# A change to a kernel

A Trainium2 kernel in Tile for eight cores. Each change is traced through the code before it is run; then its result is given, and at the end why.

## The inputs

From the reference program:

~~~python
kernel_name = 'mk_seq_postln_d1_jaxref_r8_fe37eb'
~~~

The reference program's inputs, by name, type and shape, before any split over the cores:

~~~text
L0_attn_hidden_states: bfloat16 [8, 1024, 128]
L0_attn_norm_w: bfloat16 [128]
L0_attn_norm_b: bfloat16 [128]
L0_attn_in_proj_w: bfloat16 [512, 128]
L0_attn_conv_w: bfloat16 [256, 1, 4]
L0_attn_conv_b: bfloat16 [256]
L0_attn_x_proj_w: bfloat16 [96, 256]
L0_attn_dt_proj_w: bfloat16 [256, 64]
L0_attn_dt_proj_b: bfloat16 [256]
L0_attn_A_log: bfloat16 [256, 16]
L0_attn_D: bfloat16 [256]
L0_attn_out_proj_w: bfloat16 [128, 256]
L0_ffn_mix_kernel: bfloat16 [3, 128]
L0_ffn_W1: bfloat16 [9, 128, 32]
L0_ffn_b1: bfloat16 [9, 32]
L0_ffn_W2: bfloat16 [9, 32, 128]
L0_ffn_b2: bfloat16 [9, 128]
L0_ffn_Wo1: bfloat16 [128, 32]
L0_ffn_bo1: bfloat16 [32]
L0_ffn_Wo2: bfloat16 [32, 9]
L0_ffn_bo2: bfloat16 [9]
L0_ffn_gamma: bfloat16 [128]
L0_ffn_beta: bfloat16 [128]
~~~

## The kernel

This version passes the check below. Lines that stand in the diff are not repeated here, as marked.

~~~python
import concourse.bass as bass
import concourse.tile as tile
from concourse import mybir
from concourse.masks import make_identity
F32 = mybir.dt.float32
FR = mybir.dt.float32r
BF = mybir.dt.bfloat16
ACT = mybir.ActivationFunctionType
ALU = mybir.AluOpType
AX = mybir.AxisListType
ENG = mybir.EngineType
B8 = ("core_a", "core_b", "hbm")
# ... lines 13 to 22 stand in the diff
def kernel(tc, ins, outs):
    nc = tc.nc
    g = {k[3:]: v for k, v in ins.items()}
    out = outs[0]
    V, S, G, T = nc.vector, nc.scalar, nc.gpsimd, nc.tensor
    with (
        tc.sbuf_pool(name="const", bufs=1) as cp,
        tc.sbuf_pool(name="work", bufs=1) as wp,
        tc.sbuf_pool(name="ring", bufs=2) as rp,
        tc.psum_pool(name="ps", bufs=1) as pp,
# ... lines 33 to 39 stand in the diff
        wx = cp.tile([96, 2, 128], BF, name="wx")
        wdt = cp.tile([128, 2, 64], BF, name="wdt")
        alog_ = cp.tile([128, 2, DS], BF, name="alog")
        dcol_ = cp.tile([128, 2], BF, name="dcol")
        wo = cp.tile([128, 2, 128], BF, name="wo")
        mk_ = cp.tile([128, 3], BF, name="mk")
        w1 = cp.tile([128, 9, 32], BF, name="w1")
        wo1 = cp.tile([128, 32], BF, name="wo1")
        w2 = cp.tile([99, 3, 128], BF, name="w2")
        wo2b = cp.tile([33, 9], BF, name="wo2b")
        bo1_ = cp.tile([32, 1], BF, name="bo1")
        b1_ = cp.tile([96, 3], BF, name="b1")
        gamb = cp.tile([128, 128], BF, name="gamb")
        betb = cp.tile([128, 128], BF, name="betb")
        idf = cp.tile([128, 128], F32, name="idf")
        idb = cp.tile([128, 128], BF, name="idb")
        mhalf = cp.tile([128, 8], F32, name="mhalf")
        zt = cp.tile([128, 512], F32, name="zt")
        col = cp.tile([128, 16], F32, name="col")
        nw, nb = col[:, 0:1], col[:, 1:2]
        cw = col[:, 2:10].rearrange("p (b k) -> p b k", b=2)
        cb, dtb = col[:, 10:12], col[:, 12:14]
        dcol = col[:, 14:16]
        winT = cp.tile([128, 512], F32, name="winT")
        wxT = cp.tile([128, 2, 96], F32, name="wxT")
        wdT = cp.tile([64, 256], F32, name="wdT")
        Aneg = cp.tile([128, 2, DS], F32, name="Aneg")
        dD = cp.tile([128, 2, 128], F32, name="dD")
        woT = cp.tile([128, 2, 128], FR, name="woT")
        cen2 = cp.tile([128, 128], BF, name="cen2")
        xT = wp.tile([128, 8, 128], BF, name="xT")
        WcT = cp.tile([128, 2, 4, 128], F32, name="WcT")
        w1m = cp.tile([128, 3, 3, 99], FR, name="w1m")
        wo1m = cp.tile([128, 3, 32], FR, name="wo1m")
        wo2 = cp.tile([33, 10], FR, name="wo2")
        pri = cp.tile([128, 9], F32, name="pri")
        idr = cp.tile([128, 128], FR, name="idr")
        rx = cp.tile([128, 384], FR, name="rx")
        rh = cp.tile([99, 3, 384], FR, name="rh")
        b1 = cp.tile([99, 3], F32, name="b1f")
        bo1 = cp.tile([32, 1], F32, name="bo1f")
        mk = cp.tile([128, 3], F32, name="mkf")
        hT = wp.tile([128, 3 + L], F32, name="hT")
# ... lines 83 to 101 stand in the diff
            Q(xb[:, 2:8, :], xsrc[:, 2:8, :])
            Q(w1[:], g["ffn_W1"][:, :, :].rearrange("p d m -> d p m"))
            Q(mk_[:], g["ffn_mix_kernel"][:, :].rearrange("k d -> d k"))
            Q(wo1[:], g["ffn_Wo1"][:, :])
            Q(wo[:], g["attn_out_proj_w"][:, :].rearrange("o (b d) -> o b d", b=2))
        def loads_c():
            for p3 in range(3):
                Q(w2[p3 * 32:(p3 + 1) * 32, :, :], g["ffn_W2"][:, :, :].rearrange("(a q) m d -> q m a d", q=3)[p3])
            Q(w2[96:99, :, :], g["ffn_b2"][:, :].rearrange("(a q) d -> q a d", q=3))
            Q(wo2b[0:32, :], g["ffn_Wo2"][:, :])
            Q(wo2b[32:33, :], g["ffn_bo2"][:].unsqueeze(0))
            Q(bo1_[:], g["ffn_bo1"][:].unsqueeze(1))
# ... lines 114 to 124 stand in the diff
            for b in range(2):
                for k in range(4):
                    wc = rp.tile([128, 128], F32, name="wc", tag="s128", bufs=6)
                    G.tensor_scalar(wc[:], win[:, b, :], cw[:, b, k:k + 1], None, ALU.mult)
                    if k == 0:
                        pt = pm()
                    T.transpose(pt[:, k * 128:(k + 1) * 128], wc[:], idf[:])
                S.copy(WcT[:, b].rearrange("p a b -> p (a b)"), pt[:])
                yield
        def prep2():
            V.tensor_scalar(cen2[:], idf[:], 2.0, -1.0 / 64.0, ALU.mult, ALU.add)
            pt = pm(BF)
            for b in range(2):
                T.transpose(pt[:, b * 128:b * 128 + 128], wo[:, b, :], idb[:])
            sm = rp.tile([128, 2], F32, name="sm")
            V.tensor_reduce(sm[:], pt[:, 0:256].rearrange("p (b m) -> p b m", b=2), AX.X, ALU.add)
            V.tensor_scalar(sm[:], sm[:], 1.0 / 128.0, None, ALU.mult)
            for b in range(2):
                V.tensor_scalar(woT[:, b, :], pt[:, b * 128:(b + 1) * 128], sm[:, b:b + 1], None, ALU.subtract)
            yield
            for h in range(2):
                pt = pm(BF)
                for i in range(4):
                    T.transpose(pt[:, i * 128:(i + 1) * 128], xb[:, h * 4 + i, :], idb[:])
                V.tensor_copy(xT[:, h * 4:h * 4 + 4, :], pt[:].rearrange("p (a b) -> p a b", a=4))
                yield
            V.tensor_copy(mk[:], mk_[:])
            V.tensor_copy(bo1[:], bo1_[:])
            V.memset(b1[:], 1.0)
            V.tensor_copy(b1[0:96, :], b1_[:])
            for k in range(3):
                V.memset(w1m[:, k, :, 96:99].bitcast(F32), 0.0)
                V.tensor_scalar(w1m[:, k, :, 0:96], w1[:].rearrange("d (a q) m -> d a (q m)", a=3), mk[:, k:k + 1], None, ALU.mult)
                V.tensor_scalar(wo1m[:, k, :], wo1[:], mk[:, k:k + 1], None, ALU.mult)
            yield
            V.memset(wo2[:].bitcast(F32), 0.0)
            V.tensor_copy(wo2[:, 0:9], wo2b[:])
            yield
            cen = rp.tile([128, 128], F32, name="cenf", bufs=1)
            V.tensor_scalar(cen[:], idf[:], -1.0 / 128.0, None, ALU.add)
            S.copy(rx[:, 0:128], cen[:])
            V.tensor_tensor(rx[:, 128:256], cen[:], gamb[:], ALU.mult)
            S.copy(rx[:, 256:384], idf[:])
            yield
            sm2 = rp.tile([99, 3], F32, name="sm2", bufs=1)
            V.tensor_reduce(sm2[:], w2[:], AX.X, ALU.add)
            V.tensor_scalar(sm2[:], sm2[:], 1.0 / 128.0, None, ALU.mult)
            V.tensor_tensor(rh[:, :, 0:128], w2[:], sm2[:].unsqueeze(2).broadcast_to([99, 3, 128]), ALU.subtract)
            V.tensor_tensor(rh[:, :, 128:256], rh[:, :, 0:128].bitcast(F32), gamb[0:99, :].unsqueeze(1).broadcast_to([99, 3, 128]), ALU.mult)
            V.memset(rh[0:96, :, 256:384].bitcast(F32), 0.0)
            S.copy(rh[96:99, :, 256:384], betb[96:99, :].unsqueeze(1).broadcast_to([3, 3, 128]))
            yield
        def rstd_of(var, n, tag):
            ve = rp.tile([128, n], F32, name="ve" + tag, tag="ve" + tag)
            V.tensor_scalar(ve[:], var, EPS, None, ALU.add)
            rs = rp.tile([128, n], F32, name="rs" + tag, tag="rs" + tag)
            G.tensor_tensor(rs[:], ve[:], mhalf[:, 0:n], ALU.pow)
            return rs
        def stats(src, n, tag):
            st = rp.tile([128, n, 6], F32, name="st" + tag, tag="st" + tag)
            mv = rp.tile([128, n, 2], F32, name="mv" + tag, tag="mv" + tag)
            for i in range(n):
                V.bn_stats(st[:, i, :], src(i))
                V.bn_aggr(mv[:, i, :], st[:, i, :])
            rs = rstd_of(mv[:, :, 1], n, tag)
            return mv, rs
        def negmean(mv, rs, n, tag):
            nm = rp.tile([128, n], F32, name="nm" + tag, tag="nm" + tag)
            V.scalar_tensor_tensor(nm[:], mv[:, :, 0], -1.0, rs[:], ALU.mult, ALU.mult)
            return nm
        fr = {}
        Bq, Cq = {}, {}
# ... lines 197 to 226 stand in the diff
            nb_c = Lc // 128
            u, dt, w, wT, xd, cd = alloc_front(0)
            make_identity(nc, idf[:])
            V.memset(hT[:, 0:3], 0.0)
# ... lines 231 to 237 stand in the diff
            pt = pm(BF)
            for b in range(4):
                T.transpose(pt[:, b * 128:(b + 1) * 128], win[:, b, :], idb[:])
            S.copy(winT[:], pt[:])
            S.copy(col[:], colb[:])
            nm = negmean(mv, rs, nb_c, "a%d" % nb_c)
            pt = pm()
            for i in range(nb_c):
                xh = rp.tile([128, 128], F32, name="xh", tag="s128", bufs=6)
                V.tensor_scalar(xh[:], xb[:, i, :], rs[:, i:i + 1], nm[:, i:i + 1], ALU.mult, ALU.add)
                T.transpose(pt[:, i * 128:(i + 1) * 128], xh[:], idf[:])
            V.tensor_scalar(hT[:, 3:3 + Lc], pt[:, 0:Lc], nw, nb, ALU.mult, ALU.add)
            S.activation(Aneg[:], alog_[:], ACT.Exp)
            G.tensor_scalar(Aneg[:], Aneg[:], -1.0, None, ALU.mult)
# ... lines 252 to 260 stand in the diff
            for b in range(2):
                pt = pm()
                T.matmul(pt[:, 0:Lc], winT[:, 256 + b * 128:256 + (b + 1) * 128], hT[:, 3:3 + Lc], start=True, stop=True)
                zp.append(pt)
            for b in range(2):
                acc, pt = accs[b]
                for k in range(2, -1, -1):
                    V.scalar_tensor_tensor(acc[:, 3 - k:], pt[:, 0:Lc - 3 + k], cw[:, b, k:k + 1], acc[:, 3 - k:], ALU.mult, ALU.add)
                if b == 0:
                    for bb in range(2):
                        S.activation(sz[:, bb, 0:Lc], zp[bb][:, 0:Lc], ACT.Silu)
                S.activation(u[:, b, 0:Lc], acc[:], ACT.Silu)
            pt = pm(BF)
            for b in range(2):
                T.transpose(pt[:, b * 96:b * 96 + 96], wx[:, b, :], idb[0:96, 0:96])
            V.tensor_copy(wxT[:].rearrange("p a b -> p (a b)"), pt[:, 0:192])
            pt = pm(BF)
            for b in range(2):
                T.transpose(pt[0:64, b * 128:b * 128 + 128], wdt[:, b, :], idb[:])
            V.tensor_copy(wdT[:], pt[0:64, 0:256])
            for b in range(2):
                V.tensor_scalar(dD[:, b, :], idf[:], dcol[:, b:b + 1], None, ALU.mult)
            pt = pm()
            for b in range(2):
                T.matmul(pt[0:96, 0:Lc], wxT[:, b, :], u[:, b, 0:Lc], start=(b == 0), stop=(b == 1))
            V.tensor_copy(xd[0:96, 0:Lc], pt[0:96, 0:Lc])
            Q(cd[:], xd[80:96, 0:Lc])
            fr[0] = (u, dt, wT, None, cd)
            ps = []
            for b in range(2):
# ... lines 291 to 322 stand in the diff
            nb_c = Lc // 128
            b0 = t0 // 128
            cs = slice(t0, t0 + Lc)
            u, dt, w, wT, xd, cd = alloc_front(c)
            tag = "a%d_%d" % (nb_c, c)
            mv, rs = stats(lambda i: xb[:, b0 + i, :], nb_c, tag)
            yield
            nm = negmean(mv, rs, nb_c, tag)
            pt = pm()
            for i in range(nb_c):
                xh = rp.tile([128, 128], F32, name="xh", tag="s128", bufs=6)
                V.tensor_scalar(xh[:], xb[:, b0 + i, :], rs[:, i:i + 1], nm[:, i:i + 1], ALU.mult, ALU.add)
                T.transpose(pt[:, i * 128:(i + 1) * 128], xh[:], idf[:])
                if i % 2 == 1:
# ... lines 337 to 356 stand in the diff
                T.matmul(pt[0:96, 0:Lc], wxT[:, b, :], u[:, b, 0:Lc], start=(b == 0), stop=(b == 1))
            yield
            S.copy(xd[0:96, 0:Lc], pt[0:96, 0:Lc])
# ... lines 360 to 398 stand in the diff
            for i in range(nb_c):
                o = po[:, i * 128:(i + 1) * 128]
                T.matmul(o, xT[:, b0 + i, :], cen2[:], start=True, stop=False)
                for b in range(2):
                    T.matmul(o, yz[:, b, i * 128:(i + 1) * 128], woT[:, b, :], start=False, stop=(b == 1))
            yield
            for i in range(nb_c):
                o = po[:, i * 128:(i + 1) * 128]
                junk = rp.tile([128, 128], F32, name="junk", tag="s128", bufs=6)
                S.activation(junk[:], o, ACT.Square, accum_out=ssq[:, i:i + 1])
                if i % 2 == 1:
                    yield
            V.tensor_scalar(ssq[:], ssq[:], 1.0 / 128.0, EPS, ALU.mult, ALU.add)
            rs = rp.tile([128, nb_c], F32, name="rsb%d" % nb_c)
            G.tensor_tensor(rs[:], ssq[:], mhalf[:, 0:nb_c], ALU.pow)
            yield
            yield
            pt = pm()
            for i in range(nb_c):
                x1 = rp.tile([128, 128], F32, name="x1", tag="s128", bufs=6)
                S.activation(x1[:], po[:, i * 128:(i + 1) * 128], ACT.Copy, scale=rs[:, i:i + 1])
                T.transpose(pt[:, i * 128:(i + 1) * 128], x1[:], idf[:])
            yield
            S.copy(x1T[:, 1 + t0:1 + t0 + Lc], pt[:, 0:Lc])
            yield
        def ffn(blks):
            n = len(blks)
            N = n * 128
            t0 = blks[0] * 128
            pt = pm()
            for k in range(3):
                T.matmul(pt[0:32, 0:N], wo1m[:, k, :], x1T[:, t0 + k:t0 + k + N], start=(k == 0), stop=(k == 2))
            th = rp.tile([33, NFMAX], FR, name="th", bufs=1)
            V.memset(th[32:33, 0:N].bitcast(F32), 1.0)
            yield
            S.activation(th[0:32, 0:N], pt[0:32, 0:N], ACT.Tanh, bias=bo1[:, 0:1])
            ps = pm()
            for i in range(n):
                T.matmul(ps[:, i * 16:i * 16 + 10], th[:, i * 128:(i + 1) * 128], wo2[:], start=True, stop=True)
            yield
            sc = ps[:, 0:n * 16].rearrange("p (i k) -> p i k", k=16)[:, :, 0:9]
            mx = rp.tile([128, 4], F32, name="mx")
            V.tensor_reduce(mx[:, 0:n], sc, AX.X, ALU.max)
            oh = rp.tile([128, 4, 9], F32, name="oh")
            V.tensor_tensor(oh[:, 0:n, :], sc, mx[:, 0:n].unsqueeze(2).broadcast_to([128, n, 9]), ALU.is_equal)
            V.tensor_tensor(oh[:, 0:n, :], oh[:, 0:n, :], pri[:].unsqueeze(1).broadcast_to([128, n, 9]), ALU.mult)
            V.tensor_reduce(mx[:, 0:n], oh[:, 0:n, :], AX.X, ALU.max)
            ohx = rp.tile([128, 3, 3, 99], BF, name="ohx", bufs=1)
            o9 = oh[:, 0:n, :].rearrange("p i (a q) -> p i a q", a=3)
            for i in range(n):
                V.tensor_scalar(ohx[:, i, :, 96:99], o9[:, i], mx[:, i:i + 1], None, ALU.is_equal)
            yield
            for i in range(n):
                S.copy(
                    ohx[:, i, :, 0:96].rearrange("p a (q m) -> p a q m", q=3),
                    ohx[:, i, :, 96:99].unsqueeze(3).broadcast_to([128, 3, 3, 32]),
                )
            yield
            hm = rp.tile([99, 3, NFMAX], FR, name="hm", bufs=1)
            for a in range(3):
                ph = pm()
# ... lines 460 to 466 stand in the diff
                    T.matmul(pk[0:99, i * 128:(i + 1) * 128], ohx[:, i, a, :], idb[:], start=True, stop=True)
# ... lines 468 to 496 stand in the diff
                cc.remote_dma_broadcast_einops(every[:], ob[:], remote_sem=recv, repeat="R p i f -> S p R i f")
                cc.wait_inc(recv, 16, acquire=[every[:]])
            for i in range(n):
                nc.sync.dma_start(out[:, (blks[i]) * 128:(blks[i] + 1) * 128, :].rearrange("r p d -> p r d"), every[:, :, i, :])
            yield
# ... lines 502 to 508 stand in the diff
        bg = []
        posted = {}
        pend = []
        def step(gen):
            try:
                next(gen)
                return True
            except StopIteration:
                return False
        def run_bg(k):
            for _ in range(k):
                while bg:
                    if step(bg[0]):
                        break
                    bg.pop(0)
        def need_front(c):
            while c not in fr:
                if not step(fgen[c]):
                    assert c in fr
        pref = [1]
        def prefetch(limit):
            while pref[0] < min(limit, NCH * 4 - 1):
                gq = pref[0] + 1
                c, q = divmod(gq, 4)
                if c not in fr:
                    return
                bd_dma(c, q)
# ... lines 536 to 560 stand in the diff
            c, n, hc = pend.pop(0)
            t0, Lc = CHUNKS[c]
            if n == 0:
# ... lines 564 to 580 stand in the diff
                bg.insert(0, pgen())
# ... lines 582 to 631 stand in the diff
~~~

## The check

Each version is built for the chip and then run in the instruction-level simulator with its race detector on. The run must end, and the outputs must be finite and agree with the reference within bounds. A version can fail by a data race, a semaphore race, a deadlock, NaN or inf, wrong values, a read of memory that it has not written, or a refusal by the build. The simulator fills memory that was never written with NaN and refuses most reads of bytes that still belong to an earlier tile. Tile gives a tile its slot at its first write; tiles of one tag take their slots in the order in which the code first writes them, while other ready work may be reordered; a deadlock over slots is found when the kernel is built. The race detector takes semaphore waits and drains, with what follows from them, as order. Queue order serves between TensorE's matmuls and transposes, except in the row-tile case below; on another engine it does not order a compute instruction's write after an earlier compute instruction's read, whatever the distance. It also counts as data races, when nothing orders them, two engines on one PSUM bank and 32-partition quadrant, reads included; two matmuls from different row tiles of one tiling mode into one bank and quadrant; and two Pool instructions in which different Q7 cores both read or both write the same 16 partitions, the cores being counted from each operand's start partition. A wait on an engine's compute instruction covers its earlier compute instructions. Most reads of SBUF or PSUM bytes last written under another tensor's name are refused, padding included.

## Change 1, to the kernel above

~~~diff
--- before.py
+++ after.py
@@ -13,10 +13,10 @@
 L = 1024
 DS = 16
 EPS = 1e-5
-CHUNKS = [(0, 256), (256, 512), (768, 256)]
+CHUNKS = [(0, 256), (256, 256), (512, 256), (768, 256)]
 NCH = len(CHUNKS)
-LMAX = 512
-FFN_AFTER = [[[0]], [[1, 2], [3, 4]], [[5, 6, 7]]]
+LMAX = 256
+FFN_AFTER = [[[0]], [[1, 2]], [[3, 4]], [[5, 6, 7]]]
 NFMAX = 384
 def input_shard_spec():
     return {"L0_attn_hidden_states": (B8, None, None)}
@@ -33,7 +33,7 @@
         tc.tile_pool(name="dram", bufs=1, space=bass.MemoryType.DRAM) as dp,
     ):
         def pm(dt=F32):
-            return pp.tile([128, 512], dt, name="m", tag="m", bufs=2)
+            return pp.tile([128, 512], dt, name="m", tag="m", bufs=3)
         xb = cp.tile([128, 8, 128], BF, name="xb")
         win = cp.tile([128, 4, 128], BF, name="win")
         colb = cp.tile([128, 16], BF, name="colb")
@@ -83,19 +83,20 @@
         sz = wp.tile([128, 2, L], F32, name="sz")
         hl = wp.tile([128, DS, 2], F32, name="hl")
         x1T = wp.tile([128, L + 2], FR, name="x1T")
-        bdd = [dp.tile([Lc // 128, 128 * 2050], F32, name="bdd%d" % i) for i, (t0, Lc) in enumerate(CHUNKS[:2])]
+        bdd = dp.tile([2, 128 * 1024 + 256], F32, name="bdd")
         Q = nc.sync.dma_start
         xsrc = g["attn_hidden_states"][0].rearrange("(i p) d -> p i d", p=128)
         def loads_a():
+            P = nc.scalar.dma_start
             Q(xb[:, 0:2, :], xsrc[:, 0:2, :])
-            Q(win[:], g["attn_in_proj_w"][:, :].rearrange("(b p) m -> p b m", p=128))
+            P(win[:], g["attn_in_proj_w"][:, :].rearrange("(b p) m -> p b m", p=128))
             Q(colb[:, 0:1], g["attn_norm_w"][:].unsqueeze(1))
             Q(colb[:, 1:2], g["attn_norm_b"][:].unsqueeze(1))
-            Q(colb[:, 2:10].rearrange("p (b k) -> p b k", b=2), g["attn_conv_w"][:, 0, :].rearrange("(b p) k -> p b k", p=128))
+            P(colb[:, 2:10].rearrange("p (b k) -> p b k", b=2), g["attn_conv_w"][:, 0, :].rearrange("(b p) k -> p b k", p=128))
             Q(colb[:, 10:12], g["attn_conv_b"][:].rearrange("(b p) -> p b", p=128))
-            Q(colb[:, 12:14], g["attn_dt_proj_b"][:].rearrange("(b p) -> p b", p=128))
+            P(colb[:, 12:14], g["attn_dt_proj_b"][:].rearrange("(b p) -> p b", p=128))
             Q(colb[:, 14:16], g["attn_D"][:].rearrange("(b p) -> p b", p=128))
-            Q(wx[:], g["attn_x_proj_w"][:, :].rearrange("o (b d) -> o b d", b=2))
+            P(wx[:], g["attn_x_proj_w"][:, :].rearrange("o (b d) -> o b d", b=2))
             Q(wdt[:], g["attn_dt_proj_w"][:, :].rearrange("(b p) r -> p b r", p=128))
             Q(alog_[:], g["attn_A_log"][:, :].rearrange("(b p) n -> p b n", p=128))
         def loads_b():
@@ -114,11 +115,17 @@
             Q(b1_[:], g["ffn_b1"][:, :].rearrange("(a q) m -> (q m) a", q=3))
             Q(gamb[:], g["ffn_gamma"][:].unsqueeze(0).broadcast_to([128, 128]))
             Q(betb[:], g["ffn_beta"][:].unsqueeze(0).broadcast_to([128, 128]))
-        def zero_bdd(i):
-            for k in range(CHUNKS[i][1] // 128):
+        def zero_bdd():
+            for k in range(2):
                 Q(
-                    bdd[i][k][0:128 * 2048].rearrange("(t a x) -> t a x", t=128, x=512),
-                    zt[:].unsqueeze(1).broadcast_to([128, 4, 512]),
+                    bdd[k][0:128 * 1024].rearrange("(t a x) -> t a x", t=128, x=512),
+                    zt[:].unsqueeze(1).broadcast_to([128, 2, 512]),
+                )
+        def order(ops):
+            for x, y in zip(ops[1:], ops):
+                tc.add_manual_dep(
+                    x.ins, y.ins.name,
+                    mybir.DependencyInfo(mybir.DependencyClass.NoSync, mybir.DependencyReason.DATA), reason="group",
                 )
         def prep1():
             pts = []
@@ -197,30 +204,32 @@
         def bd_dma(c, q):
             t0, Lc = CHUNKS[c]
             nb_c = Lc // 128
-            bd = rp.tile([128, nb_c, 2, 128, 2], FR, name="Bd", tag="Bd", bufs=4)
-            src = bdd[c % 2][:, 0:128 * 2048].rearrange("i (t x) -> t i x", t=128)
-            Q(bd[:].bitcast(F32).rearrange("t i a j r -> t i (a j r)"), src[:, :, q * 512:(q + 1) * 512])
+            bd = rp.tile([128, nb_c, 64, 4], FR, name="Bd", tag="Bd", bufs=6)
+            src = bdd[:, 0:128 * 1024].rearrange("i (t x) -> t i x", t=128)
+            Q(bd[:].bitcast(F32).rearrange("t i j r -> t i (j r)"), src[:, :, q * 256:(q + 1) * 256])
             Bq[c, q] = bd
         def c_dma(c, q):
             t0, Lc = CHUNKS[c]
-            Cb = rp.tile([128, 4, Lc], F32, name="Cb", tag="Cb", bufs=3)
+            Cb = rp.tile([128, 4, Lc], F32, name="Cb", tag="Cb", bufs=6)
             Q(Cb[:], fr[c][4][4 * q:4 * q + 4, :].unsqueeze(0).broadcast_to([128, 4, Lc]))
             Cq[c, q] = Cb
+        def halves(ap, i):
+            return ap.rearrange("p (h i j) -> p i h j", h=2, i=2)[:, i]
         def alloc_front(c):
             u = rp.tile([128, 2, LMAX], F32, name="u")
             dt = rp.tile([128, 2, LMAX], F32, name="dt")
-            w = rp.tile([128, 2, LMAX], F32, name="w", tag="w", bufs=1)
+            w = rp.tile([128, 2, LMAX], F32, name="w", bufs=1)
             wT = rp.tile([128, LMAX // 128, 256], FR, name="wT")
             xd = rp.tile([99, LMAX], F32, name="xd", tag="xd", bufs=1)
             cd = dp.tile([DS, CHUNKS[c][1]], F32, name="cd%d" % c)
             return u, dt, w, wT, xd, cd
-        def diag_write(c, xd, pt, BT):
-            nb_c = CHUNKS[c][1] // 128
-            for i in range(nb_c):
-                Q(
-                    bdd[c % 2][i].rearrange("(t x) -> t x", t=128)[:, 0:2048].rearrange("t (a q) -> t a q", q=256)[:, :, 0:2],
-                    BT[:, i, :].rearrange("t (a r) -> t a r", r=2),
-                )
+        def diag_write(c, BT):
+            for i in range(CHUNKS[c][1] // 128):
+                for hf in range(2):
+                    Q(
+                        bdd[i][hf * 65536:hf * 65536 + 64 * 1028].rearrange("(s x) -> s x", s=64)[:, 0:1024].rearrange("s (a y) -> s a y", y=256)[:, :, 0:4],
+                        BT[hf * 64:(hf + 1) * 64, i, :].rearrange("t (a r) -> t a r", r=4),
+                    )
         def front0():
             c = 0
             t0, Lc = CHUNKS[0]
@@ -231,7 +240,7 @@
             V.memset(zt[:], 0.0)
             G.memset(mhalf[:], -0.5)
             loads_a()
-            zero_bdd(0)
+            zero_bdd()
             loads_b()
             V.tensor_copy(idb[:], idf[:])
             mv, rs = stats(lambda i: xb[:, i, :], nb_c, "a%d" % nb_c)
@@ -252,9 +261,9 @@
             V.tensor_copy(idr[:], idf[:])
             accs = []
             for b in range(2):
-                pt = pp.tile([128, LMAX], F32, name="y%d" % b, tag="y%d" % b, bufs=1)
+                pt = pp.tile([128, LMAX, 4], F32, name="v", tag="v", bufs=2).rearrange("p a b -> p (a b)")
                 T.matmul(pt[:, 0:Lc], winT[:, b * 128:(b + 1) * 128], hT[:, 3:3 + Lc], start=True, stop=True)
-                acc = rp.tile([128, LMAX], F32, name="cacc", tag="dA", bufs=6)[:, 0:Lc]
+                acc = rp.tile([128, LMAX], F32, name="cacc", tag="dA", bufs=14)[:, 0:Lc]
                 S.activation(acc[:], pt[:, 0:Lc], ACT.Identity, scale=cw[:, b, 3:4], bias=cb[:, b:b + 1])
                 accs.append((acc, pt))
             zp = []
@@ -291,32 +300,33 @@
                 pt = pm()
                 T.matmul(pt[:, 0:Lc], wdT[:, b * 128:(b + 1) * 128], xd[0:64, 0:Lc], start=True, stop=True)
                 ps.append(pt)
-            bt = pp.tile([128, LMAX], F32, name="y0", tag="y0", bufs=1)
-            for i in range(nb_c):
-                T.transpose(bt[:, i * 32:(i + 1) * 32], xd[64:96, i * 128:(i + 1) * 128], idf[64:96, 64:96])
+            bt = pm()
+            for i in range(nb_c):
+                T.transpose(bt[:, i * 32:(i + 1) * 32], halves(xd[64:96, :], i), idf[64:96, 64:96])
             BT = rp.tile([128, LMAX // 128, DS], F32, name="BT")
             V.tensor_copy(BT[:, 0:nb_c, :], bt[:, 0:nb_c * 32].rearrange("p (i k) -> p i k", k=32)[:, :, 0:DS])
-            diag_write(0, xd, None, BT)
-            bd = rp.tile([128, nb_c, 2, 128, 2], FR, name="Bd", tag="Bd", bufs=4)
+            diag_write(0, BT)
+            bd = rp.tile([128, nb_c, 64, 4], FR, name="Bd", tag="Bd", bufs=6)
             Bq[0, 0] = bd
             for i in range(nb_c):
-                V.tensor_tensor(
-                    bd[:, i],
-                    idf[:].unsqueeze(1).unsqueeze(3).broadcast_to([128, 2, 128, 2]),
-                    BT[:, i, 0:4].rearrange("p (a r) -> p a r", r=2).unsqueeze(2).broadcast_to([128, 2, 128, 2]),
-                    ALU.mult,
-                )
+                for hf in range(2):
+                    hs_ = slice(hf * 64, hf * 64 + 64)
+                    V.tensor_tensor(
+                        bd[hs_, i],
+                        idf[hs_, hf * 64:hf * 64 + 64].unsqueeze(2).broadcast_to([64, 64, 4]),
+                        BT[hs_, i, 0:4].unsqueeze(1).broadcast_to([64, 64, 4]),
+                        ALU.mult,
+                    )
             c_dma(0, 0)
             for b in range(2):
                 S.activation(dt[:, b, 0:Lc], ps[b][:, 0:Lc], ACT.Softplus, bias=dtb[:, b:b + 1])
                 V.tensor_tensor(w[:, b, 0:Lc], dt[:, b, 0:Lc], u[:, b, 0:Lc], ALU.mult)
                 pt = pm()
                 for i in range(nb_c):
-                    T.transpose(pt[:, i * 128:(i + 1) * 128], w[:, b, i * 128:(i + 1) * 128], idf[:])
+                    T.transpose(pt[:, i * 128:(i + 1) * 128], halves(w[:, b, :], i), idf[:])
                 V.tensor_copy(wT[:, 0:nb_c, b * 128:(b + 1) * 128], pt[:, 0:Lc].rearrange("p (a b) -> p a b", b=128))
             bd_dma(0, 1)
             c_dma(0, 1)
-            zero_bdd(1)
             loads_c()
         def front(c):
             t0, Lc = CHUNKS[c]
@@ -337,20 +347,22 @@
                     yield
             S.activation(hT[:, 3 + t0:3 + t0 + Lc], pt[:, 0:Lc], ACT.Identity, scale=nw, bias=nb)
             yield
-            us = []
-            for b in range(2):
-                pt = pm()
-                us.append(pt)
-                for k in range(4):
-                    T.matmul(pt[:, 0:Lc], WcT[:, b, k, :], hT[:, t0 + k:t0 + k + Lc], start=(k == 0), stop=(k == 3))
-                    if k % 2 == 1:
-                        yield
-            for b in range(2):
-                S.activation(u[:, b, 0:Lc], us[b][:, 0:Lc], ACT.Silu, bias=cb[:, b:b + 1])
-            for b in range(2):
-                pt = pm()
-                T.matmul(pt[:, 0:Lc], winT[:, 256 + b * 128:256 + (b + 1) * 128], hT[:, 3 + t0:3 + t0 + Lc], start=True, stop=True)
-                S.activation(sz[:, b, cs], pt[:, 0:Lc], ACT.Silu)
+            zp = pm().rearrange("p (b t) -> p b t", b=2)
+            up = pm().rearrange("p (b t) -> p b t", b=2)
+            with tc.manual_schedule(engines={ENG.PE}):
+                for b in range(2):
+                    T.matmul(zp[:, b], winT[:, 256 + b * 128:256 + (b + 1) * 128], hT[:, 3 + t0:3 + t0 + Lc], start=True, stop=True)
+                for b in range(2):
+                    for k in range(4):
+                        T.matmul(up[:, b], WcT[:, b, k, :], hT[:, t0 + k:t0 + k + Lc], start=(k == 0), stop=(k == 3))
+            for _ in range(4):
+                yield
+            with tc.high_priority():
+                order([
+                    S.activation(u[:, 1, 0:Lc], up[:, 1], ACT.Silu, bias=cb[:, 1:2]),
+                    S.activation(u[:, 0, 0:Lc], up[:, 0], ACT.Silu, bias=cb[:, 0:1]),
+                    S.activation(sz[:, :, cs], zp, ACT.Silu),
+                ])
             yield
             pt = pm()
             for b in range(2):
@@ -360,39 +372,36 @@
             Q(cd[:], xd[80:96, 0:Lc])
             bt = pm()
             for i in range(nb_c):
-                T.transpose(bt[:, i * 32:(i + 1) * 32], xd[64:96, i * 128:(i + 1) * 128], idf[64:96, 64:96])
+                T.transpose(bt[:, i * 32:(i + 1) * 32], halves(xd[64:96, :], i), idf[64:96, 64:96])
             yield
             BT = rp.tile([128, LMAX // 128, DS], F32, name="BT")
             S.copy(BT[:, 0:nb_c, :], bt[:, 0:nb_c * 32].rearrange("p (i k) -> p i k", k=32)[:, :, 0:DS])
-            diag_write(c, xd, None, BT)
-            ps = []
-            for b in range(2):
-                pt = pm()
-                T.matmul(pt[:, 0:Lc], wdT[:, b * 128:(b + 1) * 128], xd[0:64, 0:Lc], start=True, stop=True)
-                ps.append(pt)
-            yield
-            yield
-            for b in range(2):
-                S.activation(dt[:, b, 0:Lc], ps[b][:, 0:Lc], ACT.Softplus, bias=dtb[:, b:b + 1])
-                V.tensor_tensor(w[:, b, 0:Lc], dt[:, b, 0:Lc], u[:, b, 0:Lc], ALU.mult)
-            yield
-            for h in range(0, nb_c, 2):
-                pt = pm()
-                for ii in range(2):
-                    for b in range(2):
-                        i = h + ii
-                        T.transpose(pt[:, (ii * 2 + b) * 128:(ii * 2 + b + 1) * 128], w[:, b, i * 128:(i + 1) * 128], idf[:])
-                yield
-                S.copy(wT[:, h:h + 2, :], pt[:].rearrange("p (a b) -> p a b", a=2))
+            diag_write(c, BT)
+            ps = pm().rearrange("p (b t) -> p b t", b=2)
+            with tc.manual_schedule(engines={ENG.PE}):
+                for b in range(2):
+                    T.matmul(ps[:, b], wdT[:, b * 128:(b + 1) * 128], xd[0:64, 0:Lc], start=True, stop=True)
+            yield
+            with tc.high_priority():
+                order([
+                    S.activation(dt[:, 1, 0:Lc], ps[:, 1], ACT.Softplus, bias=dtb[:, 1:2]),
+                    S.activation(dt[:, 0, 0:Lc], ps[:, 0], ACT.Softplus, bias=dtb[:, 0:1]),
+                ])
+            V.tensor_tensor(w[:], dt[:], u[:], ALU.mult)
+            yield
+            pt = pm()
+            for i in range(2):
+                for b in range(2):
+                    T.transpose(pt[:, (i * 2 + b) * 128:(i * 2 + b + 1) * 128], halves(w[:, b, :], i), idf[:])
+            S.copy(wT[:], pt[:].rearrange("p (a b) -> p a b", a=2))
             fr[c] = (u, dt, wT, None, cd)
             yield
         def post(c):
             t0, Lc = CHUNKS[c]
             nb_c = Lc // 128
             b0 = t0 // 128
-            yz = rp.tile([128, 2, LMAX], FR, name="yz", tag="w", bufs=1)
-            for b in range(2):
-                V.tensor_tensor(yz[:, b, 0:Lc], ypt[c][b][:, 0:Lc], sz[:, b, t0:t0 + Lc], ALU.mult)
+            yz = rp.tile([128, 2, LMAX], FR, name="yz", bufs=1)
+            V.tensor_tensor(yz[:], ypt[c][:], sz[:, :, t0:t0 + Lc], ALU.mult)
             yield
             po = pm()
             ssq = rp.tile([128, nb_c], F32, name="ssq%d" % nb_c)
@@ -460,7 +469,7 @@
                 for k in range(3):
                     T.matmul(ph[0:99, 0:N], w1m[:, k, a, :], x1T[:, t0 + k:t0 + k + N], start=(k == 0), stop=(k == 2))
                 yield
-                h1 = rp.tile([99, LMAX], F32, name="h1", tag="xd", bufs=1)
+                h1 = rp.tile([99, NFMAX], F32, name="h1")
                 S.activation(h1[:, 0:N], ph[0:99, 0:N], ACT.Identity, bias=b1[:, a:a + 1])
                 pk = pm()
                 for i in range(n):
@@ -468,29 +477,31 @@
                 V.tensor_tensor(hm[:, a, 0:N], h1[:, 0:N], pk[0:99, 0:N], ALU.mult)
                 yield
             ob = rp.tile([128, n, 128], BF, name="ob%d" % t0, bufs=1)
+            ssq = rp.tile([128, 4], F32, name="ssqc")
+            xg = rp.tile([128, 3, 256], F32, name="xg")
             for i in range(n):
                 pc = pm()
                 T.matmul(pc[:, 0:384], x1T[:, 1 + t0 + i * 128:1 + t0 + (i + 1) * 128], rx[:], start=True, stop=False)
                 for a in range(3):
                     T.matmul(pc[:, 0:384], hm[:, a, i * 128:(i + 1) * 128], rh[:, a, :], start=False, stop=(a == 2))
                 yield
-                ssq = rp.tile([128, 1], F32, name="ssqc")
                 junk = rp.tile([128, 128], F32, name="junk", tag="s128", bufs=6)
-                S.activation(junk[:], pc[:, 0:128], ACT.Square, accum_out=ssq[:])
-                xb1 = rp.tile([128, 128], F32, name="xb1", tag="s128", bufs=6)
-                S.copy(xb1[:], pc[:, 256:384])
-                V.tensor_scalar(ssq[:], ssq[:], 1.0 / 128.0, EPS, ALU.mult, ALU.add)
-                rs = rp.tile([128, 1], F32, name="rsc")
-                G.tensor_tensor(rs[:], ssq[:], mhalf[:, 0:1], ALU.pow)
+                S.activation(junk[:], pc[:, 0:128], ACT.Square, accum_out=ssq[:, i:i + 1])
+                S.copy(xg[:, i, :], pc[:, 128:384])
                 yield
-                t2 = rp.tile([128, 128], F32, name="t2", tag="s128", bufs=6)
-                V.scalar_tensor_tensor(t2[:], pc[:, 128:256], rs[:, 0:1], xb1[:], ALU.mult, ALU.add)
-                mv, rs = stats(lambda i: t2[:], 1, "d")
-                yield
-                nm = negmean(mv, rs, 1, "d")
-                yield
-                S.activation(ob[:, i, :], t2[:], ACT.Identity, scale=rs[:, 0:1], bias=nm[:, 0:1])
-                yield
+            V.tensor_scalar(ssq[:, 0:n], ssq[:, 0:n], 1.0 / 128.0, EPS, ALU.mult, ALU.add)
+            rs = rp.tile([128, 4], F32, name="rsc")
+            G.tensor_tensor(rs[:, 0:n], ssq[:, 0:n], mhalf[:, 0:n], ALU.pow)
+            yield
+            t2 = rp.tile([128, 3, 128], F32, name="t2")
+            for i in range(n):
+                V.scalar_tensor_tensor(t2[:, i, :], xg[:, i, 0:128], rs[:, i:i + 1], xg[:, i, 128:256], ALU.mult, ALU.add)
+            mv, rs = stats(lambda i: t2[:, i, :], n, "d%d" % n)
+            yield
+            nm = negmean(mv, rs, n, "d%d" % n)
+            for i in range(n):
+                V.tensor_scalar(ob[:, i, :], t2[:, i, :], rs[:, i:i + 1], nm[:, i:i + 1], ALU.mult, ALU.add)
+            yield
             every = rp.tile([128, 8, n, 128], BF, name="ev%d" % t0, bufs=1)
             with tc.collective(replica_groups=[list(range(8))], shared_outs=[every[:]], sems=1) as cc:
                 (recv,) = cc.sems
@@ -502,7 +513,7 @@
         def ffns(c):
             for blks in FFN_AFTER[c]:
                 yield from ffn(blks)
-        units = [(c, p, b) for c in range(NCH) for p in range(8) for b in range(2)]
+        units = [(c, q, b) for c in range(NCH) for q in range(4) for b in range(2)]
         NU = len(units)
         vt, da, ypt = {}, {}, {}
         fgen = {}
@@ -536,25 +547,28 @@
                 c_dma(c, q)
                 pref[0] = gq
         def do_v(k):
-            c, p, b = units[k]
+            c, q, b = units[k]
             t0, Lc = CHUNKS[c]
             need_front(c)
-            if (c, p // 2) not in Bq:
-                prefetch(c * 4 + p // 2)
+            if (c, q) not in Bq:
+                prefetch(c * 4 + q)
             wT = fr[c][2]
-            Bd = Bq[c, p // 2]
-            vp = pp.tile([128, LMAX, 2], F32, name="v", tag="v", bufs=2)
-            for i in range(Lc // 128):
-                T.matmul(vp[:, i * 128:(i + 1) * 128, :], wT[:, i, b * 128:(b + 1) * 128], Bd[:, i, p % 2], start=True, stop=True)
+            Bd = Bq[c, q]
+            vp = pp.tile([128, LMAX, 4], F32, name="v", tag="v", bufs=2)
+            for i in range(2):
+                for hf in range(2):
+                    hs_ = slice(hf * 64, hf * 64 + 64)
+                    o = hf * 128 + i * 64
+                    T.matmul(vp[:, o:o + 64, :], wT[hs_, i, b * 128:(b + 1) * 128], Bd[hs_, i], start=True, stop=True)
             vt[k] = vp
         def do_a(k):
-            c, p, b = units[k]
+            c, q, b = units[k]
             t0, Lc = CHUNKS[c]
             need_front(c)
             dt = fr[c][1]
-            for r in range(2):
-                n = 2 * p + r
-                dA = rp.tile([128, LMAX], F32, name="dA", tag="dA", bufs=6)
+            for r in range(4):
+                n = 4 * q + r
+                dA = rp.tile([128, LMAX], F32, name="dA", tag="dA", bufs=14)
                 S.activation(dA[:, 0:Lc], dt[:, b, 0:Lc], ACT.Exp, scale=Aneg[:, b, n:n + 1])
                 da[k, r] = dA
         def do_y():
@@ -564,17 +578,15 @@
                 if c > 0:
                     while not posted.get(c - 1):
                         run_bg(1)
+                ypt[c] = pp.tile([128, 2, LMAX], F32, name="y", tag="y", bufs=1)
+            y = ypt[c]
+            T.matmul(y[:], idr[:], hc, start=(n == 0), stop=(n == DS - 1))
+            if n == 0:
                 u = fr[c][0]
-                ypt[c] = []
                 for b in range(2):
-                    y = pp.tile([128, LMAX], F32, name="y%d" % b, tag="y%d" % b, bufs=1)
-                    T.matmul(y[:, 0:Lc], dD[:, b, :], u[:, b, 0:Lc], start=True, stop=False)
-                    ypt[c].append(y)
-            for b in range(2):
-                T.matmul(ypt[c][b][:, 0:Lc], idr[:], hc[:, b, 0:Lc], start=False, stop=(n == DS - 1))
+                    T.matmul(y[:, b, 0:Lc], dD[:, b, :], u[:, b, 0:Lc], start=False, stop=False)
             if n == DS - 1:
                 def pgen():
-                    first = True
                     for _ in post(c):
                         posted[c] = True
                         yield
@@ -582,50 +594,49 @@
                 bg.append(ffns(c))
         with tc.manual_schedule(engines={ENG.Activation, ENG.DVE, ENG.PE, ENG.Pool, ENG.SP}):
             front0()
-        AHEAD = 3
-        BGK = [3, 3, 3]
-        with tc.manual_schedule(engines={ENG.Activation}):
-            V.memset(x1T[:, 0:1].bitcast(F32), 0.0)
-            V.memset(x1T[:, L + 1:L + 2].bitcast(F32), 0.0)
-            G.iota(pri[:], pattern=[[-1, 9]], base=16, channel_multiplier=0, allow_small_or_imprecise_dtypes=True)
-            for c in range(1, NCH):
-                fgen[c] = front(c)
-            bg.append(prep1())
-            bg.append(fgen[1])
-            bg.append(prep2())
-            hs = {}
-            do_v(0)
-            for k in range(AHEAD):
-                do_a(k)
-            for k in range(NU):
-                c, p, b = units[k]
-                t0, Lc = CHUNKS[c]
-                if p == 0 and b == 0 and c > 0 and c + 1 < NCH:
-                    bg.append(fgen[c + 1])
-                prefetch(c * 4 + p // 2 + 2)
-                if k + 1 < NU:
-                    do_v(k + 1)
-                if k + AHEAD < NU:
-                    do_a(k + AHEAD)
-                if b == 0:
-                    hs = [rp.tile([128, 2, LMAX], F32, name="h", bufs=4) for _ in range(2)]
-                for r in range(2):
-                    n = 2 * p + r
-                    init = 0.0 if c == 0 else hl[:, n, b:b + 1]
-                    V.tensor_tensor_scan(hs[r][:, b, 0:Lc], da.pop((k, r))[:, 0:Lc], vt[k][:, 0:Lc, r], init, ALU.mult, ALU.add)
-                if b == 1:
-                    Cb = Cq[c, p // 2]
-                    for r in range(2):
-                        n = 2 * p + r
-                        hc = rp.tile([128, 2, LMAX], FR, name="hc", bufs=3)
-                        G.tensor_tensor(hc[:, :, 0:Lc], hs[r][:, :, 0:Lc], Cb[:, n % 4, :].unsqueeze(1).broadcast_to([128, 2, Lc]), ALU.mult)
-                        if c + 1 < NCH:
-                            S.copy(hl[:, n, :], hs[r][:, :, Lc - 1])
-                        pend.append((c, n, hc))
-                while len(pend) > (2 if b == 1 else 1):
-                    do_y()
-                run_bg(BGK[c])
-            while pend:
+        AHEAD = 2
+        BGK = 4
+        V.memset(x1T[:, 0:1].bitcast(F32), 0.0)
+        V.memset(x1T[:, L + 1:L + 2].bitcast(F32), 0.0)
+        G.iota(pri[:], pattern=[[-1, 9]], base=16, channel_multiplier=0, allow_small_or_imprecise_dtypes=True)
+        for c in range(1, NCH):
+            fgen[c] = front(c)
+        bg.append(prep1())
+        bg.append(fgen[1])
+        bg.append(prep2())
+        do_v(0)
+        for k in range(AHEAD):
+            do_a(k)
+        hp = {}
+        for k in range(NU):
+            c, q, b = units[k]
+            t0, Lc = CHUNKS[c]
+            if q == 0 and b == 0 and c > 0 and c + 1 < NCH:
+                bg.insert(0, fgen[c + 1])
+            prefetch(c * 4 + q + 3)
+            if k + 1 < NU:
+                do_v(k + 1)
+            if k + AHEAD < NU:
+                do_a(k + AHEAD)
+            if b == 0:
+                hp = [rp.tile([128, 2, 2, LMAX], F32, name="h", bufs=5) for _ in range(2)]
+            for r in range(4):
+                n = 4 * q + r
+                init = 0.0 if c == 0 else hl[:, n, b:b + 1]
+                V.tensor_tensor_scan(hp[r // 2][:, r % 2, b, 0:Lc], da.pop((k, r))[:, 0:Lc], vt[k][:, 0:Lc, r], init, ALU.mult, ALU.add)
+                if b == 1 and r % 2 == 1:
+                    Cb = Cq[c, q]
+                    h = hp[r // 2]
+                    hc = rp.tile([128, 2, 2, LMAX], FR, name="hc", bufs=4)
+                    G.tensor_tensor(hc[:], h[:], Cb[:, r - 1:r + 1, :].unsqueeze(2).broadcast_to([128, 2, 2, Lc]), ALU.mult)
+                    if c + 1 < NCH:
+                        G.tensor_copy(hl[:, n - 1:n + 1, :], h[:, :, :, Lc - 1])
+                    pend.append((c, n - 1, hc[:, 0]))
+                    pend.append((c, n, hc[:, 1]))
+                run_bg(1)
+            while len(pend) > (2 if b == 0 else 4):
                 do_y()
-            while bg:
-                run_bg(1)
+        while pend:
+            do_y()
+        while bg:
+            run_bg(1)
~~~

### Trace

1. Hunks in order.
   - CHUNKS: four of 256; LMAX 256; FFN_AFTER regrouped.
   - Tag m: 3 slots.
   - bdd: one DRAM tile [2, 131328]. Some loads move to the scalar queue; zero_bdd runs once; `order` is new.
   - bd_dma, c_dma, halves, diag_write: Bd is [128, 2, 64, 4] with 6 slots; Cb has 6.
   - front0: the in-projection tiles `pt` that the conv reads move to tag v, bt to tag m; dA has 14 slots.
   - front(c): zp, up and ps each fill one bank; NoSync order edges are added.
   - post: yz gets its own tag. ffn: norms are batched over the group.
   - Units (c, q, b); do_v uses 64-row tiles; y is one bank; h 5 slots, hc 4; the hl copy moves to Pool; ACT manual scheduling is dropped.

2. PSUM space. m: 3 × 2 KiB is 3 banks. v: 256 × 4 × 4 B is 4 KiB, 2 banks, two slots, 4 banks. y: 2 × 256 × 4 B is 1 bank. The total is exactly 8. In SBUF, Bd falls from 4 × 8 KiB to 6 × 2 KiB and u, dt, wT, w halve; h and hc grow 4 KiB each, xg and t2 add 9 KiB, dA 2 KiB. The net is smaller.

3. Row tiles in do_v. `wT[hs_, i, ...]` starts at partition 0 or 64, so two row tiles of one mode run together. Do they meet in a bank? `o = hf * 128 + i * 64`, 16 B per position: hf=0 writes bytes 0–2047, hf=1 bytes 2048–4095. Each row tile owns one bank of the slot, on every reuse. The Trainium skill's PSUM page says different row tiles may not share a bank; here they never do. Each output is 256 fp32 columns. The second `start=True` in a bank clears only bits, and nothing accumulates there. In tag m, wdT and th (K = 33) use row 0 of the 64-row mode, while bt uses 32 rows at 64; no two row tiles of one mode meet there.

4. Time mapping. `halves` takes [p, 256] as (h i j) with j = 64 and gives [p, 2, 64]. Transposed partition hf*64+j is time hf*128 + i*64 + j. do_v writes position `hf*128 + i*64 + j`. These agree. For i=1, hf=1, j=63 that is time 255.

5. DRAM diagonal. A reader takes t*1024 + q*256 + j*4 + r. diag_write uses hf*65536 + s*1028 + a*256 + r; with t = hf*64+s that is t*1024 + a*256 + s*4 + r. It matches with a = q, j = s. The slice ends at 65536 + 65792 = 131328, the exact tile length. The hf=0 half touches at most 64764 + 771 = 65535, so the halves do not overlap. zero_bdd covers 0–131071, all that is read. front0's direct Bd uses `idf[hs_, hf*64:...]`, the right diagonal block, with both inputs starting in the same quadrant.

6. One bdd for all chunks: can diag_write(c+1) be traced before a read of chunk c? pref starts at 1. At k=0, `prefetch(3)` issues q=2 and 3 of chunk 0 before any background step. For c ≥ 1, do_a(8c) at k=8c−2 calls need_front(c), so front(c) is traced by then; at k=8c, `prefetch(c * 4 + 3)` issues every remaining read of chunk c. fgen[c+1] is inserted just before that call but first stepped in `run_bg(1)` after it. need_front(c+1) comes at k=8c+6. So reads precede the overwrite in trace order, and the tracked dependence on the same DRAM tile holds it. This closes the riskiest value question. Limit 15 is the last index.

7. Rings. Bd and Cb: the newest is cur+3, so six slots reuse cur−3, whose readers are already traced. dA: units k, k+1, k+2 need 12 of 14. hc: pend holds 2 after b=0, so one tile plus two new is 3 of 4. h: two new plus two draining, of 5. u, dt, wT at c+1 replace c−1, whose readers are traced.

8. Tag m with suspended generators. front(c+1) is at the head from k=8c: its steps are stats, transposes, hT, four empty yields (4–7), then the activations at step 8. pgen is inserted after unit 8c+1, that is after 8 steps, when zp and up already have readers traced. po, pt and at most one ffn tile then need 3. In front0's ordered queues, ps0, ps1 and bt fill 3; the BT copy frees bt before the w transposes, and each Softplus frees one ps. No cycle appears.

9. y accumulation. n=0 issues `T.matmul(y[:], idr[:], hc, start=(n == 0), ...)` over 512 columns, then dD with start=False on both halves. The bits are set everywhere, so dD adds. Overlapping writes keep order. up has b=0 finished before b=1's start clears bits, pinned by `manual_schedule(engines={ENG.PE})`. `pgen` traces yz before `posted` lets the next y tile be written.

10. post's po has two column groups in one bank without a PE pin; could block 1's start slip between block 0's matmuls? Same-bank TensorE writes to one tensor keep queue order under the tracker, so the trace order stands.

11. Prerequisites. prep1 (2 steps), front(1) (13) and prep2 (about 8) fit in chunk 0's 32 steps, so WcT precedes front(1) and woT, rx precede post(0). ffn reads one token beyond: groups end at tokens 127, 383, 639, 1023 and need 128, 384, 640 and the zero column; x1T holds 256, 512, 768, 1024.

12. ffn. xg, ssq, t2 are read only for i < n, all written. Pool reads h and Cb from partition 0 in SBUF only, with a [128, 2, 2, 256] broadcast that matches. The hl copy's reader in chunk c+1 is a tracked dependence.

13. Builder questions: a 3-D operand in `T.transpose`, `.rearrange` on a tile, and add_manual_dep's use of `x.ins` with `y.ins.name`. The first is a legal step/count pattern; the call matches the documented form, later instruction on earlier. No printed line contradicts them.

14. No fault follows. The riskiest access is the paired row tiles of do_v, closed by `o = hf * 128 + i * 64`; next is the single bdd, closed by `prefetch(c * 4 + q + 3)`. The forecast is a pass, the remaining doubt lying in builder acceptance and scheduling.

Verdict before the run: it passes the check (chance of passing: 77 in 100).

### Result

The version was refused by the build.

~~~text
AssertionError: matmul: the stationary operand (lhsT) lowers to [[256, 32], [128, 2], [1, 64]], which must be a [K, M] pattern with exactly one free dimension (got 3 dims including the partition dim); slice or rearrange lhsT so its free dims merge (the compiler back end: "RHS AP can only have one free dimension")
~~~

## Trying a fix

The message concerns a TensorE stationary operand. Its [256, 32] is the partition step and count of `xd[64:96, :]`; [128, 2] and [1, 64] are h and j left by `halves(xd[64:96, :], i)`. The half step is 128 while one run holds 64, so they cannot merge. `T.transpose` passes its data as lhsT, which takes one free dimension. The change's `halves` calls set this off, first in `front0`; `front(c)` repeats it, and both transposes of `w` have the same split. Step 13 asked about this operand but wrongly accepted it. A repair must make each i block 128 contiguous elements while keeping the time map. `w` feeds only transposes, so its multiply can store i, h, j order. `xd` also feeds `cd` and the dt matmul in natural order, so its rows need a reordered copy.

~~~diff
--- before.py
+++ after.py
@@ -214,6 +214,8 @@
             Q(Cb[:], fr[c][4][4 * q:4 * q + 4, :].unsqueeze(0).broadcast_to([128, 4, Lc]))
             Cq[c, q] = Cb
-        def halves(ap, i):
-            return ap.rearrange("p (h i j) -> p i h j", h=2, i=2)[:, i]
+        def halves(ap):
+            return ap.rearrange("p (h i j) -> p i h j", h=2, i=2)
+        def packed(ap):
+            return ap.rearrange("p (i h j) -> p i h j", i=2, h=2)
         def alloc_front(c):
             u = rp.tile([128, 2, LMAX], F32, name="u")
@@ -301,7 +303,9 @@
                 T.matmul(pt[:, 0:Lc], wdT[:, b * 128:(b + 1) * 128], xd[0:64, 0:Lc], start=True, stop=True)
                 ps.append(pt)
+            xs = rp.tile([96, LMAX], F32, name="xs", tag="xs", bufs=1)
+            V.tensor_copy(packed(xs[64:96, :]), halves(xd[64:96, :]))
             bt = pm()
             for i in range(nb_c):
-                T.transpose(bt[:, i * 32:(i + 1) * 32], halves(xd[64:96, :], i), idf[64:96, 64:96])
+                T.transpose(bt[:, i * 32:(i + 1) * 32], xs[64:96, i * 128:(i + 1) * 128], idf[64:96, 64:96])
             BT = rp.tile([128, LMAX // 128, DS], F32, name="BT")
             V.tensor_copy(BT[:, 0:nb_c, :], bt[:, 0:nb_c * 32].rearrange("p (i k) -> p i k", k=32)[:, :, 0:DS])
@@ -321,8 +325,8 @@
             for b in range(2):
                 S.activation(dt[:, b, 0:Lc], ps[b][:, 0:Lc], ACT.Softplus, bias=dtb[:, b:b + 1])
-                V.tensor_tensor(w[:, b, 0:Lc], dt[:, b, 0:Lc], u[:, b, 0:Lc], ALU.mult)
+                V.tensor_tensor(packed(w[:, b, :]), halves(dt[:, b, :]), halves(u[:, b, :]), ALU.mult)
                 pt = pm()
                 for i in range(nb_c):
-                    T.transpose(pt[:, i * 128:(i + 1) * 128], halves(w[:, b, :], i), idf[:])
+                    T.transpose(pt[:, i * 128:(i + 1) * 128], w[:, b, i * 128:(i + 1) * 128], idf[:])
                 V.tensor_copy(wT[:, 0:nb_c, b * 128:(b + 1) * 128], pt[:, 0:Lc].rearrange("p (a b) -> p a b", b=128))
             bd_dma(0, 1)
@@ -371,7 +375,9 @@
             S.copy(xd[0:96, 0:Lc], pt[0:96, 0:Lc])
             Q(cd[:], xd[80:96, 0:Lc])
+            xs = rp.tile([96, LMAX], F32, name="xs", tag="xs", bufs=1)
+            V.tensor_copy(packed(xs[64:96, :]), halves(xd[64:96, :]))
             bt = pm()
             for i in range(nb_c):
-                T.transpose(bt[:, i * 32:(i + 1) * 32], halves(xd[64:96, :], i), idf[64:96, 64:96])
+                T.transpose(bt[:, i * 32:(i + 1) * 32], xs[64:96, i * 128:(i + 1) * 128], idf[64:96, 64:96])
             yield
             BT = rp.tile([128, LMAX // 128, DS], F32, name="BT")
@@ -388,10 +394,11 @@
                     S.activation(dt[:, 0, 0:Lc], ps[:, 0], ACT.Softplus, bias=dtb[:, 0:1]),
                 ])
-            V.tensor_tensor(w[:], dt[:], u[:], ALU.mult)
+            for b in range(2):
+                V.tensor_tensor(packed(w[:, b, :]), halves(dt[:, b, :]), halves(u[:, b, :]), ALU.mult)
             yield
             pt = pm()
             for i in range(2):
                 for b in range(2):
-                    T.transpose(pt[:, (i * 2 + b) * 128:(i * 2 + b + 1) * 128], halves(w[:, b, :], i), idf[:])
+                    T.transpose(pt[:, (i * 2 + b) * 128:(i * 2 + b + 1) * 128], w[:, b, i * 128:(i + 1) * 128], idf[:])
             S.copy(wT[:], pt[:].rearrange("p (a b) -> p a b", a=2))
             fr[c] = (u, dt, wT, None, cd)
~~~

Every affected transpose now reads one run of 128 elements, and transposed partition hf*64+j remains time hf*128+i*64+j. The vector operands need three free dimensions, a form the kernel already uses. `xs` adds 1 KiB per partition and no PSUM. Its one slot is rewritten only after the tracked transposes. The main doubt is what the early refusal hid: the `order` edges, row tiles, scheduling and the detector have not yet been exercised in full. Chance of passing: 66 in 100.

The patched version passed the check.

The pass confirms that contiguous transpose inputs cure the fault, and that the forecast's doubts hid no second one; no hunk was tested alone, and nothing was run on a chip. The try's sentence that a repair "must make each i block 128 contiguous elements" asks for more than the message does: one free dimension is enough, and elements at one constant step, or a run of 64 taken alone, also have just one. The patch adds no order edge by hand, but gives up part of the change: the single multiply over `w[:]` in `front(c)` is two again, and each chunk gains a copy into the one `xs` slot, rewritten only after the previous chunk's transposes.

## Why change 1 failed

The rule comes from the message: a stationary operand must be a [K, M] pattern with exactly one free dimension. The Trainium skill's TensorE page states that a transpose is a matmul, `out = in.T @ identity`, and that a matmul is `lhsT.T @ rhs`, so the transposed data is the stationary operand. Before the change, slices of the form `i * 128:(i + 1) * 128` gave these transposes one contiguous run and kept them within the rule.

On a chip. The build refuses this version, so no program exists and nothing reaches a chip.

The trace in hindsight. Step 13 raised the right place, asked about "a 3-D operand in `T.transpose`", and closed it with "The first is a legal step/count pattern". A general step/count form was taken to hold for the stationary operand, and no printed line says that it does. Step 14's "No fault follows" rests on that answer and is false with it.

Step 4 had already written the shape down as [p, 2, 64], but tested only the time mapping. That mapping was right, and the patched version keeps it. Comparing the 64 elements of a run with the step of 128 between halves would have shown there that two free dimensions remain. The Trainium skill's fast-weight-load constraint speaks of a single column step, a hint but not the rule.

To carry over. When a change replaces a contiguous slice by a rearranged view as the input of a TensorE transpose, write out its step/count pairs and check that the free dimensions merge into one, because that input is the stationary operand.
